# A change to a kernel

A Trainium2 kernel in raw Bass. Each change is traced through the code before it is run; then its result is given, and at the end why.

## The inputs

From the reference program:

~~~python
kernel_name = 'mk_seq_preln_d1_jaxref_r8_3473b1'
~~~

The reference program's inputs, by name, type and shape:

~~~text
L0_attn_tokens: float32 [16, 256, 128]
L0_attn_Wqg: float32 [128, 1280]
L0_attn_Wkv: float32 [128, 1280]
L0_attn_Wout: float32 [1024, 128]
L0_ffn_gate_kernel: float32 [128, 16]
L0_ffn_gate_bias: float32 [16]
L0_ffn_w_gate: float32 [16, 128, 64]
L0_ffn_w_up: float32 [16, 128, 64]
L0_ffn_w_down: float32 [16, 64, 128]
L0_ffn_sw_gate: float32 [128, 128]
L0_ffn_sw_up: float32 [128, 128]
L0_ffn_sw_down: float32 [128, 128]
~~~

## The kernel

This version passes the check below. Parts that the changes do not touch are left out, as marked.

~~~python
import math
from contextlib import ExitStack
import concourse.bass as bass
from concourse import mybir
F32 = mybir.dt.float32
F32R = mybir.dt.float32r
I32 = mybir.dt.int32
ALU = mybir.AluOpType
ACT = mybir.ActivationFunctionType
AX = mybir.AxisListType
P = 128
EPS_LN = 1e-5
# ... lines 13 to 17 left out
def kernel_body(nc, tokens, Wqg, Wkv, Wout, gate_kernel, gate_bias,
                               w_gate, w_up, w_down, sw_gate, sw_up, sw_down, out):
    B, N, D = tokens.shape
    E, _, M = w_gate.shape
    T = N // P
    DV = 64
    H = Wout.shape[0] // DV
    DK = Wqg.shape[1] // H - DV
    NP = H // 2
    EC = E // 2
    FC = EC + 1
    NG = 4
    EG = E // NG
    TOP_K = 4
    HK = H * DK
    HV = H * DV
    SLOTS = NP
    assert D == P and T == 2 and DK == 16 and 2 * M == P and 2 * DV == P and H == E == 16 and FC == 9
    SKIP = ("-", "skip", 0)
    FILL = [
# ... lines 38 to 42 left out
        [("O", "y", 0), ("O", "y", 1), ("L", "qk", 0)],
        [("F", "gu", 6), ("L", "qk", 1), ("L", "v", 0), ("F", "gu", 7)],
# ... lines 45 to 50 stand in the diff
             ("O", "rB", 0), ("O", "rB", 1), ("F", "cT", 0), ("F", "gu", 8), ("O", "rB", 2), ("O", "rB", 3), ("F", "cB", 0),
             ("O", "y", 0), ("F", "cB", 1), ("O", "y", 1), ("F", "cB", 2), ("F", "cB", 3), ("O", "x2T", 0), SKIP],
# ... lines 53 to 59 left out
    def fill(s):
        return ENDS.get(s, FILL)
    def order(s):
# ... lines 63 to 69 stand in the diff
        return (j - 1) % FC if b == B - 1 else j
# ... lines 71 to 76 left out
    def stages(s):
        on = {k for k, d in OFFSET.items() if k != "N" and 0 <= s + d < B}
        return on | {"N"} if on & {"P", "O"} else on
    FIRST_STEP, LAST_STEP = -2, B + 2
    with ExitStack() as ctx:
        def sb(name, shape, dt=F32):
            return ctx.enter_context(nc.sbuf_tensor(name, shape, dt))
        def sem(name):
            return ctx.enter_context(nc.semaphore(name))
        wqk = [sb(f"wqk_{k}", [P, 2 * HK], F32R) for k in ("hi", "lo")]
        wv = [sb(f"wv_{k}", [P, HV], F32R) for k in ("hi", "lo")]
        wg = [sb(f"wg_{k}", [P, HV], F32R) for k in ("hi", "lo")]
        weg = [sb(f"weg_{k}", [P, FC * P], F32R) for k in ("hi", "lo")]
        weu = [sb(f"weu_{k}", [P, FC * P], F32R) for k in ("hi", "lo")]
# ... lines 91 to 96 left out
        pick = sb("pick", [P, 3 * H])
        head16 = sb("head16", [P, 32])
        sel = sb("sel", [P, NP, P], F32R)
        lower = sb("lower", [P, NG, NG])
# ... lines 101 to 108 stand in the diff
        xh, xl = ([sb(f"{name}{q}", [P, N], F32R) for q in range(2)] for name in ("xh", "xl"))
        qk_parts = sb("qk_parts", [P, 2, 2, 2, N], F32R)
        qk_sq = sb("qk_sq", [P, 2, 2, N])
        qkt = [sb(f"qkt{q}", [P, 2, NP, N], F32R) for q in range(2)]
        qk_rows = [nc.dram_tensor(f"qk_rows{q}", [2 * 2 * NP * 2 * DK, N], F32, kind="Internal").ap() for q in range(2)]
        v = [sb(f"v{m}", [P, T, HV]) for m in range(3)]
        r = [sb(f"r{k}", [P, 2 * N]) for k in range(2)]
        p = [sb(f"p{k}", [P, 2 * N]) for k in range(4)]
# ... lines 117 to 124 stand in the diff
        xn2 = sb("xn2", [P, T, D])
# ... lines 126 to 131 stand in the diff
        def activations(b):
            return it_last if b == B - 1 else it
        o_sb = sb("o_sb", [P, T, D])
        st1, mv1 = sb("st1", [P, T, 6]), sb("mv1", [P, T, 2])
        st2, mv2 = sb("st2", [P, T, 6]), sb("mv2", [P, T, 2])
        minus_half = sb("minus_half", [P, 1])
        var1, rstd1 = sb("var1", [P, T]), sb("rstd1", [P, T])
# ... lines 139 to 142 left out
        ssqk = sb("ssqk", [P, T, 2 * H])
        n2 = ss[:, NS:]
        rk2, vs = sb("rk2", [P, T, H]), sb("vs", [P, T, H])
        rq2 = [sb(f"rq2_{q}", [P, T, H]) for q in range(2)]
# ... lines 147 to 154 left out
        ps_s = [ctx.enter_context(nc.psum_tensor(f"ps_s{k}", [P, 512], F32)) for k in range(2)]
        ps_a = ctx.enter_context(nc.psum_tensor("ps_a", [P, 512], F32))
        ps_d = ctx.enter_context(nc.psum_tensor("ps_d", [P, 512], F32))
        ps_f = [ctx.enter_context(nc.psum_tensor(f"ps_f{k}", [P, 512], F32)) for k in range(4)]
# ... lines 159 to 171 left out
        eq, comb = scratch(240, [T, NG, NG]), scratch(272, [T, E])
        repl = scratch(304, [T, EB])
# ... lines 174 to 180 stand in the diff
        out_stored = sem("out_stored")
        consts_pool, consts_dve = sem("consts_pool"), sem("consts_dve")
        w_hi, w_lo = sem("w_hi"), sem("w_lo")
        done = {k: sem(f"{k}_done") for k in JOBS}
        read = {k: sem(f"{k}_read") for k in JOBS}
        scores_done, values_done = sem("scores_done"), sem("values_done")
        relu_done, probs_done = sem("relu_done"), sem("probs_done")
# ... lines 188 to 193 stand in the diff
        n_ready, tanh_n, r_ready = sem("n_ready"), sem("tanh_n"), sem("r_ready")
        ln2_ready, x2h_ready = sem("ln2_ready"), sem("x2h_ready")
        silu_done, c_ready = sem("silu_done"), sem("c_ready")
        c_stored, c_spread, it_scaled, ch_t = sem("c_stored"), sem("c_spread"), sem("it_scaled"), sem("ch_t")
        pool_gated = sem("pool_gated")
        ch_l, ch_p, ch_o, ch_n, ch_f = (sem(f"ch_{k}") for k in "lponf")
# ... lines 200 to 206 left out
        def wait(eng, semaphore, value):
            if not isinstance(value, int) or value > 0:
                eng.wait_ge(semaphore, value)
# ... lines 210 to 215 stand in the diff
        def _(sp):
            def load_x(b, q):
                sp.dma_start(x_in[q][:], tokens[b].rearrange("(t p) d -> p t d", p=P)).then_inc(x_loaded[q], 16)
            load_x(0, 0)
# ... lines 220 to 239 stand in the diff
            def load_qk(q):
                rows = qk_rows[q].rearrange("(l a k e d) n -> l a e d k n", l=2, a=2, e=2, d=DK)
                both = qk_rows[q].rearrange("(l m e d) n -> l e d m n", l=2, e=2, d=DK)
                for e in range(2):
                    for slot in range(4):
                        at = 64 * e + DK * slot
                        dst = qkt[q][at:at + DK, :, :, :].bitcast(F32)
                        lq, lk = slot // 2, slot % 2
                        if lq == lk:
                            sp.dma_start(dst.rearrange("p a k n -> p (a k) n"), both[lq, e]).then_inc(qk_loaded[q], 16)
                        else:
                            sp.dma_start(dst[:, 0], rows[lq, 0, e]).then_inc(qk_loaded[q], 16)
                            sp.dma_start(dst[:, 1], rows[lk, 1, e]).then_inc(qk_loaded[q], 16)
# ... lines 253 to 261 left out
            def step(s, q, on, at):
# ... lines 263 to 266 left out
                if "A" in on:
                    wait(sp, read["y"], 2 * (s - 1))
                    sp.dma_start(x_res[q][:], tokens[s].rearrange("(t p) d -> p t d", p=P)).then_inc(x_back[q], 16)
                if "F" in on and at < B:
                    spread_combine(s - 2)
                if "L" in on:
                    b = s + 2
# ... lines 274 to 284 stand in the diff
        @block.gpsimd
        def _(pool):
            n = [0]
            def built(ins):
                n[0] += 1
                ins.then_inc(consts_pool, 1)
                pool.wait_ge(consts_pool, n[0])
            built(pool.memset(minus_half[:], -0.5))
# ... lines 293 to 316 stand in the diff
                for j in range(FC):
                    if gated_by_pool(b, j):
                        part = activations(b)[:, chunk(b, j), :]
                        pool.wait_ge(read["gu"], FC * b + j + 1)
                        pool.tensor_tensor(part, part, cb[:, j % NP, :], ALU.mult).then_inc(pool_gated, 1)
            def scale_values(b, half, ts):
                pool.wait_ge(vs_ready, b + 1)
                pool.wait_ge(read["v"], 4 * b + 4)
                for t in ts:
                    view = v[b % 3][:, t, half * 512:(half + 1) * 512].rearrange("p (h d) -> p h d", d=DV)
                    scale = vs[:, t, half * NP:(half + 1) * NP]
                    pool.tensor_tensor(view, view, broadcast(scale, [P, NP, DV], 2), ALU.mult).then_inc(v_normed, 1)
            def step(s, q, on, at):
                if at in (B, B + 1):
                    gate_up_copies(s - 2)
# ... lines 332 to 346 stand in the diff
                    if k == 6 and "O" in on:
                        pool.wait_ge(ch_n, 3 * s)
                        root(rstd2, var2, rstd2_ready)
                    if "F" in on and at < B and k in (5, 6, 7):
                        b = s - 2
                        for j in ((0, 1), (2,), (3,))[k - 5]:
# ... lines 353 to 355 left out
                            pool.tensor_tensor(part, part, cb[:, 2 * j:2 * j + 2, :], ALU.mult).then_inc(it_scaled, 1)
            run_flat(step)
# ... lines 358 to 375 stand in the diff
                    for t in range(T):
                        last = pe.transpose(ps[:, tok[t]], xn[:, t, :], ident[:])
                elif kind == "qk":
                    if j == 0:
                        pe.wait_ge(xh_ready, b + 1)
                        pe.wait_ge(read["xT"], b + 1)
# ... lines 382 to 387 stand in the diff
                elif kind == "g":
# ... lines 389 to 391 left out
                elif kind == "ones":
                    sums = []
# ... lines 394 to 471 left out
            def wait_for_bank(n, s, at):
                m, d = n - 4, 0
                while True:
# ... lines 475 to 477 left out
                    stage, kind, j = order(at + d)[m]
                    if stage in stages(at + d):
                        break
                    if at + d < FIRST_STEP:
                        return
# ... lines 483 to 490 stand in the diff
                            wait(pe, relu_done, 16 * b + 2 * k + e - 1)
                        rows = slice(64 * e, 64 * e + 64)
# ... lines 493 to 495 left out
                        if t == T - 1:
# ... lines 497 to 503 stand in the diff
                    for stage, kind, j in fill(at)[k]:
                        if kind == "y2" and at == B + 2:
# ... lines 506 to 508 left out
                        elif stage in on:
# ... lines 510 to 519 stand in the diff
                        if k in (0, 4):
# ... lines 521 to 532 left out
        def _(act):
            act.wait_ge(consts_pool, 1)
            act.activation(carrier2[:], minus_half[0:1, 0:1], ACT.Silu)
# ... lines 536 to 577 stand in the diff
                    act.wait_ge(done[kind], count)
                    act.activation(v[b % 3][:, j // 2, (j % 2) * 512:(j % 2 + 1) * 512], ps[:], ACT.Copy)
                    wait(act, sums_done, 4 * b + j - 1)
                    act.activation(squares_at(j), ps[:], ACT.Square).then_inc(read[kind], 1)
# ... lines 582 to 607 left out
                elif kind == "gu":
# ... lines 609 to 611 left out
                    act.activation(activations(b)[:, chunk(b, j), :], ps[:, 0:N], ACT.Silu).then_inc(silu_done, 1)
                    if gated_by_pool(b, j):
                        wait(act, pool_gated, gated_so_far(b, j) - NP)
                        act.activation(cb[:, j % NP, :], ps[:, N:2 * N], ACT.Copy).then_inc(read[kind], 1)
# ... lines 616 to 646 stand in the diff
            class Chain:
                def __init__(self, semaphore, per, b):
                    self.semaphore, self.per, self.b, self.n = semaphore, per, b, 0
                def __call__(self, ins, apart=False):
                    self.n += 1
                    assert self.n <= self.per
                    ins.then_inc(self.semaphore, 1)
                    dve.wait_ge(self.semaphore, self.b * self.per + self.n)
                    if apart:
                        dve.memset(carrier[:], 0.0)
                def end(self):
                    assert self.n == self.per, self.n
# ... lines 659 to 662 left out
            def newton(link):
                m, y, t = ss[:], roots, half_m[:]
                link(dve.tensor_tensor(t, m, y, ALU.mult))
                link(dve.scalar_tensor_tensor(out=t, in0=t, scalar=-0.5, in1=y, op0=ALU.mult, op1=ALU.mult))
                link(dve.scalar_tensor_tensor(out=y, in0=t, scalar=1.5, in1=y, op0=ALU.add, op1=ALU.mult))
            NORM_OPS, P_OPS, O_OPS, F_OPS = 11, 2, 4, 17
            def row_stats(link, x, st, mv, var):
                for t in range(T):
                    last = dve.bn_stats(st[:, t, :], x[:, t, :])
                link(last, apart=True)
                for t in range(T):
                    last = dve.bn_aggr(mv[:, t, :], st[:, t, :])
                link(last)
                link(dve.tensor_scalar(var[:], mv[:, :, 1], EPS_LN, None, ALU.add))
            copies = [0]
            def normed_rows(which, x, mv, rstd, dst, ready):
                seen = rstd_seen[which]
                copies[0] += 1
                dve.tensor_copy(seen, rstd[:]).then_inc(rstd_copied, 1)
                dve.wait_ge(rstd_copied, copies[0])
                for t in range(T):
                    last = dve.scalar_tensor_tensor(out=dst[:, t, :], in0=x[:, t, :], scalar=mv[:, t, 0:1],
                                                    in1=seen[:, t:t + 1].broadcast_to([P, D]),
                                                    op0=ALU.subtract, op1=ALU.mult)
                last.then_inc(ready, 1)
            n = [0]
            def built(ins):
                n[0] += 1
                ins.then_inc(consts_dve, 1)
                dve.wait_ge(consts_dve, n[0])
# ... lines 693 to 702 left out
                last = dve.memset(lower[:, g, 0:g], 1.0)
# ... lines 704 to 733 stand in the diff
                dve.wait_ge(read["v"], 4 * b + j + 1)
                dve.tensor_reduce(ssv[:, t, half * NP:(half + 1) * NP],
                                  squares_at(j).rearrange("p (h d) -> p h d", d=DV), AX.X, ALU.add)\
                   .then_inc(sums_done, 1)
            def head_sums(P_on, O_on, s):
                dve.wait_ge(done["nT"], s + 2)
                sums = bank[("nT", 0)][:, 0:T * 3 * H].rearrange("p (t h) -> p t h", t=T)
                if O_on:
                    last = dve.tensor_copy(n2.rearrange("p (t h) -> p t h", t=T), sums[:, :, 0:H])
                if P_on:
                    last = dve.tensor_scalar(ssqk[:], sums[:, :, H:3 * H], MIN_NORM2, None, ALU.max)
                last.then_inc(read["nT"], 1)
            def norms_start(link, P_on, O_on, s):
                if P_on:
                    dve.wait_ge(sums_done, 4 * s + 8)
                dve.wait_ge(read["nT"], s + 2)
                seed(link)
            def head_norms(link, b, c):
                c = c[:].rearrange("p t h -> p (t h)")
                link(dve.tensor_tensor(n_too, n2, rn2, ALU.mult))
# ... lines 754 to 763 stand in the diff
                dve.wait_ge(tanh_n, b + 1)
# ... lines 765 to 767 left out
            def split(link, dst, src, ready):
                hi = dst[:, :, 0, :]
# ... lines 770 to 825 left out
            def step(s, q, on, at):
# ... lines 827 to 837 left out
                        dve.tensor_tensor(part, bank[("gu", c)][:, N:2 * N], part, ALU.mult).then_inc(read["gu"], 1)
# ... lines 839 to 843 left out
                        dve.tensor_tensor(part, bank[("rB", j)][:].rearrange("p (c n) -> p c n", n=N), part, ALU.mult)\
# ... lines 845 to 860 left out
                        dve.tensor_tensor(o_sb[:, t, :], bank[("y2", t)][:, 0:D], x1[pq][:, t, :], ALU.add)\
# ... lines 862 to 871 left out
                def gated_heads(k):
                    if ("A" in on and k > 0) or (O and k == 0):
                        pair, ab = (k - 1, s) if k > 0 else (NP - 1, b)
                        dve.wait_ge(a2_done, 8 * ab + pair + 1)
                        dve.wait_ge(gate_ready, 4 * ab + pair // 2 + 1)
                        part = heads3[ab % 3][:, pair, :]
                        dve.tensor_tensor(part, ps_a[:, 0:N], part, ALU.mult).then_inc(aw_done, 1)
# ... lines 879 to 895 left out
                    dve.tensor_tensor(x2l[:], bank[("x2T", 0)][:, 0:N], x2h[:].bitcast(F32), ALU.subtract)\
# ... lines 897 to 926 left out
                def last_experts():
# ... lines 928 to 936 left out
                    gate_up([7])
# ... lines 938 to 943 stand in the diff
                    return last_experts()
                for k in range(SLOTS):
# ... lines 946 to 980 left out
                    if k == 3:
# ... lines 982 to 987 left out
                        if L_on:
# ... lines 989 to 996 stand in the diff
                        if O:
# ... lines 998 to 1000 left out
                        gated_heads(k)
# ... lines 1002 to 1017 stand in the diff
                            residual_row(1)
# ... lines 1019 to 1024 stand in the diff
                        gated_heads(k)
                        if F:
# ... lines 1027 to 1034 stand in the diff
                            second_norm()
                        if F:
# ... lines 1037 to 1063 left out
~~~

## The check

Each version is built for the chip and then run in the instruction-level simulator with its race detector on. The run must end, and the outputs must be finite and agree with the reference within bounds. A version can fail by a data race, a semaphore race, a deadlock, NaN or inf, wrong values, a read of memory that it has not written, or a refusal by the build. The simulator fills memory that was never written with NaN and refuses most reads of bytes that still belong to an earlier tile.

## Change 1, to the kernel above

~~~diff
--- before.py
+++ after.py
@@ -45,6 +45,26 @@
         [("L", "v", 1), ("F", "gu", 8), ("O", "x2T", 0), ("L", "v", 2), SKIP, SKIP],
     ]
     ENDS = {
+        -2: [
+            [("L", "xT", 0)], [("L", "qk", 0), ("L", "qk", 1), ("L", "v", 0)], [("L", "qs", 0), ("L", "ks", 0)],
+            [("L", "v", 1), SKIP], [], [], [], [],
+        ],
+        -1: [
+            [("N", "ones", 0), ("P", "v", 2)], [("P", "v", 3), ("N", "nT", 0)], [("P", "qs", 1), ("P", "ks", 1)],
+            [("L", "xT", 0), ("P", "g", 0)], [], [], [], [],
+        ],
+        0: [
+            [("A", "qs", 2), ("A", "ks", 2), ("A", "g", 1)], [("A", "qs", 3), ("A", "ks", 3), ("P", "qk", 0)],
+            [("P", "qk", 1), ("P", "v", 0), ("A", "g", 2)], [("P", "v", 1), ("P", "v", 2), ("A", "g", 3)],
+            [("P", "v", 3), ("N", "ones", 0), ("L", "xT", 0)], [("N", "nT", 0), ("L", "qk", 0), ("L", "qk", 1)],
+            [("P", "g", 0), ("L", "v", 0), ("P", "g", 1)], [("L", "v", 1), ("L", "v", 2), SKIP],
+        ],
+        1: [
+            [("A", "g", 2), ("P", "v", 3), ("N", "ones", 0)], [("N", "nT", 0), ("A", "g", 3)], [("F", "gu", 0), ("P", "g", 0), ("P", "g", 1)],
+            [("P", "g", 2), ("O", "rT", 0)], [("O", "rB", 0), ("O", "rB", 1), ("O", "rB", 2), ("L", "xT", 0), ("O", "rB", 3)],
+            [("P", "g", 3), ("O", "y", 0), ("O", "y", 1), ("L", "qk", 0)], [("L", "qk", 1), ("L", "v", 0)],
+            [("L", "v", 1), ("O", "x2T", 0), ("L", "v", 2)],
+        ],
         B: [
             [("F", "lg", 0), ("N", "ones", 0), ("D", "y2", 0), ("N", "nT", 0), ("D", "y2", 1), ("F", "gu", 0), ("F", "gu", 1),
              ("F", "gu", 2), ("F", "gu", 3), ("F", "gu", 4), ("F", "gu", 5), ("O", "rT", 0), ("F", "gu", 6), ("F", "gu", 7),
@@ -63,7 +83,7 @@
         return [job for slot in fill(s) for job in slot]
     assert all(len(plan) == SLOTS and sum(len(slot) for slot in plan) % 4 == 0 for plan in (FILL, *ENDS.values()))
     OFFSET = {"L": 2, "P": 1, "N": 1, "A": 0, "O": -1, "F": -2, "D": -3}
-    JOBS = {"xT": 1, "qk": 2, "v": 4, "g": 4, "ones": 1, "nT": 1, "rT": 1, "rB": 4, "y": 2,
+    JOBS = {"xT": 1, "qk": 2, "qs": NP // 2, "ks": NP // 2, "v": 4, "g": 4, "ones": 1, "nT": 1, "rT": 1, "rB": 4, "y": 2,
             "x2T": 1, "lg": 1, "gu": FC, "cD": 1, "cT": 1, "cB": 4, "y2": 2}
     BY_DMA = B - 2
     def chunk(b, j):
@@ -101,8 +121,7 @@
         big = sb("big", [P, 4 * NP * N])
         a2 = big[:, 0:NP * N].rearrange("p (c n) -> p c n", n=N)
         heads3 = [big[:, m * NP * N:(m + 1) * NP * N].rearrange("p (c n) -> p c n", n=N) for m in (1, 2, 3)]
-        raw_experts = 4 * NP * N - 2 * FC * P
-        assert 2 * (HK + HV) <= 2 * NP * N <= raw_experts
+        assert 2 * (HK + HV) <= 2 * NP * N
         x_in = [sb(f"x_in{q}", [P, T, D]) for q in range(2)]
         x_res = [sb(f"x_res{q}", [P, T, D]) for q in range(2)]
         xn = sb("xn", [P, T, D])
@@ -117,8 +136,9 @@
         rs = sb("rs", [P, T, 2, H])
         rt, ct = sb("rt", [P, N], F32R), sb("ct", [P, N], F32R)
         sq = sb("sq", [P, 2 * 512])
-        selraw = sq[:, 0:NP * P].rearrange("p (c n) -> p c n", n=P)
+        selraw = big[:, 3 * NP * N:3 * NP * N + NP * P].rearrange("p (c n) -> p c n", n=P)
         comb_rows, ctr, cb = sb("comb_rows", [P, T, E]), sb("ctr", [E, N]), sb("cb", [P, NP, N])
+        qk_spread = qkt[1][:, 0].rearrange("p (a l c) n -> p a l (c n)", a=2, l=2)
         c_rows = nc.dram_tensor("c_rows", [2, NP * N], F32, kind="Internal").ap()
         x1 = [sb(f"x1_{q}", [P, T, D]) for q in range(2)]
         n2row = sb("n2row", [P, N])
@@ -126,6 +146,8 @@
         x2t = xn2[:].rearrange("p t d -> p (t d)")
         x2h, x2l = sb("x2h", [P, N], F32R), sb("x2l", [P, N], F32R)
         it = sb("it", [P, FC, N])
+        raw_experts = it[:].rearrange("p c n -> p (c n)")
+        assert FC * N == 2 * FC * P
         cs = sb("cs", [P, T, 2, E])
         it_last = big[:, 2 * NP * N:2 * NP * N + FC * N].rearrange("p (c n) -> p c n", n=N)
         assert (B - 1) % 3 == 0
@@ -174,7 +196,8 @@
         bank = {}
         def place_banks(s):
             bank.clear()
-            bank.update({job[1:]: ps_f[n % 4] for n, job in enumerate(order(s)) if job != SKIP})
+            for n, job in enumerate(order(s)):
+                bank[job] = bank[job[1:]] = ps_f[n % 4]
         x_loaded, x_back = ([sem(f"{name}{q}") for q in range(2)] for name in ("x_loaded", "x_back"))
         w_loaded = [sem(f"w_loaded{k}") for k in range(4)]
         c_loaded = sem("c_loaded")
@@ -188,6 +211,7 @@
         a2_done, aw_done = sem("a2_done"), sem("aw_done")
         ln1_ready, xh_ready, rstd1_ready, rstd2_ready = sem("ln1_ready"), sem("xh_ready"), sem("rstd1_ready"), sem("rstd2_ready")
         qk_squared = sem("qk_squared")
+        wg_low, high_copied = sem("wg_low"), sem("high_copied")
         qk_stored, qk_loaded = [sem(f"qk_stored{q}") for q in range(2)], [sem(f"qk_loaded{q}") for q in range(2)]
         sums_done, vs_ready, v_normed = sem("sums_done"), sem("vs_ready"), sem("v_normed")
         gate_ready = sem("gate_ready")
@@ -210,6 +234,10 @@
         def broadcast(ap, shape, at):
             return ap.unsqueeze(at).broadcast_to(shape)
         QK_LOADS = 12 * 16
+        def moved_by_dma(b):
+            return (b + 1) // 2
+        def low_parts_alone(b):
+            return b in (1, 2)
         def squares_at(j):
             return sq[:, (j % 2) * 512:(j % 2 + 1) * 512]
         @block.sync
@@ -220,20 +248,20 @@
             sp.dma_start(big[:, 0:HK + HV], Wqg).then_inc(w_loaded[0], 16)
             sp.dma_start(big[:, HK + HV:2 * (HK + HV)], Wkv).then_inc(w_loaded[3], 16)
             load_x(1, 1)
-            base = raw_experts
-            for w, sw in ((w_gate, sw_gate), (w_up, sw_up)):
-                k = 1 if w is w_gate else 2
-                sp.dma_start(big[:, base:base + E * M].rearrange("p (e m) -> p e m", m=M),
-                             w.rearrange("e h m -> h e m")).then_inc(w_loaded[k], 16)
-                sp.dma_start(big[:, base + E * M:base + FC * P], sw).then_inc(w_loaded[k], 16)
-                base += FC * P
             sp.dma_start(wout[:], Wout.rearrange("(c p) n -> p c n", p=P)).then_inc(c_loaded, 16)
             sp.dma_start(wdown[:, 0:EC, :], w_down.rearrange("(c e) m h -> (e m) c h", e=2)).then_inc(c_loaded, 16)
             sp.dma_start(wdown[:, EC, :], sw_down).then_inc(c_loaded, 16)
             sp.dma_start(wroute[:], gate_kernel).then_inc(c_loaded, 16)
             sp.dma_start(bias[:], gate_bias.rearrange("(a e) -> a e", a=1).broadcast_to([P, E])).then_inc(c_loaded, 16)
+            def load_experts():
+                base = 0
+                for k, w, sw in ((1, w_gate, sw_gate), (2, w_up, sw_up)):
+                    sp.dma_start(raw_experts[:, base:base + E * M].rearrange("p (e m) -> p e m", m=M),
+                                 w.rearrange("e h m -> h e m")).then_inc(w_loaded[k], 16)
+                    sp.dma_start(raw_experts[:, base + E * M:base + FC * P], sw).then_inc(w_loaded[k], 16)
+                    base += FC * P
             def store_qk(b, q):
-                wait(sp, qk_loaded[q], (b - q) * (QK_LOADS // 2))
+                wait(sp, qk_loaded[q], moved_by_dma(b - 2) * QK_LOADS)
                 rows = qk_rows[q].rearrange("(l p) n -> p l n", p=P)
                 sp.dma_start(rows, qk_parts[:].rearrange("p l a c n -> p (l a c) n").bitcast(F32))\
                   .then_inc(qk_stored[q], 16)
@@ -274,11 +302,14 @@
                     if b + 2 < B:
                         sp.wait_ge(ln1_ready, b + 1)
                         load_x(b + 2, q)
-                    sp.wait_ge(read["qk"], 2 * b + 2)
-                    store_qk(b, q)
-                    sp.wait_ge(qk_stored[q], (b - q) * 8 + 16)
-                    wait(sp, scores_done, 16 * (b - 1))
-                    load_qk(q)
+                    if b > 0:
+                        sp.wait_ge(read["qk"], 2 * b + 2)
+                        store_qk(b, q)
+                        sp.wait_ge(qk_stored[q], moved_by_dma(b) * 16)
+                        wait(sp, scores_done, 16 * (b - 1))
+                        load_qk(q)
+                    if b == 1:
+                        load_experts()
             for s in range(FIRST_STEP, LAST_STEP + 1):
                 step(s, s % 2, stages(s), s)
             sp.wait_ge(out_stored, 16 * B)
@@ -293,24 +324,40 @@
             built(pool.memset(ident[:], 0.0))
             built(pool.affine_select(out=ident[:], in_=ident[:], compare_op=ALU.not_equal, fill=1.0, base=0,
                                      pattern=[[-1, P]], channel_multiplier=1))
-            def tables():
+            built(pool.memset(pick[:], 0.0))
+            view = pick[:, 0:H].rearrange("p (a j e) -> p a j e", j=4, e=2)
+            built(pool.affine_select(out=view, in_=view, compare_op=ALU.not_equal, fill=1.0, base=0,
+                                     pattern=[[-2, 2], [-32, 4], [-1, 2]], channel_multiplier=1))
+            view = pick[:, H:3 * H].rearrange("p (c j) -> p c j", j=8)
+            built(pool.affine_select(out=view, in_=view, compare_op=ALU.not_equal, fill=1.0, base=-8,
+                                     pattern=[[-32, 4], [-1, 8]], channel_multiplier=1))
+            built(pool.memset(head16[:], 1.0))
+            built(pool.affine_select(out=head16[:], in_=head16[:], compare_op=ALU.is_ge, fill=0.0, base=8 * DK,
+                                     pattern=[[-DK, 32]], channel_multiplier=1))
+            built(pool.affine_select(out=head16[:], in_=head16[:], compare_op=ALU.is_ge, fill=0.0, base=DK - 1 - 8 * DK,
+                                     pattern=[[DK, 32]], channel_multiplier=-1))
+            built(pool.memset(qkt[1][:, 0].bitcast(F32), 0.0))
+            for a in range(2):
+                for l in range(2):
+                    view = qk_spread[:, a, l].rearrange("p (m k d) -> p m k d", k=4, d=DK)
+                    view = view[:, :, 2 * l:2 * l + 2] if a == 0 else view[:, :, l::2]
+                    built(pool.affine_select(out=view, in_=view.bitcast(F32), compare_op=ALU.not_equal, fill=1.0, base=0,
+                                             pattern=[[-DK, 2 * NG], [0, 2], [-1, DK]], channel_multiplier=1))
+            def select_table():
                 built(pool.memset(selraw, 0.0))
                 for part in range(2):
                     view = selraw.rearrange("k c (e m) -> k c e m", e=2)
                     built(pool.affine_select(out=view, in_=view, compare_op=ALU.not_equal, fill=1.0, base=-H * part,
                                              pattern=[[-2, NP], [-1, 2], [0, DV]], channel_multiplier=1))
-                built(pool.memset(pick[:], 0.0))
-                view = pick[:, 0:H].rearrange("p (a j e) -> p a j e", j=4, e=2)
-                built(pool.affine_select(out=view, in_=view, compare_op=ALU.not_equal, fill=1.0, base=0,
-                                         pattern=[[-2, 2], [-32, 4], [-1, 2]], channel_multiplier=1))
-                view = pick[:, H:3 * H].rearrange("p (c j) -> p c j", j=8)
-                built(pool.affine_select(out=view, in_=view, compare_op=ALU.not_equal, fill=1.0, base=-8,
-                                         pattern=[[-32, 4], [-1, 8]], channel_multiplier=1))
-                built(pool.memset(head16[:], 1.0))
-                built(pool.affine_select(out=head16[:], in_=head16[:], compare_op=ALU.is_ge, fill=0.0, base=8 * DK,
-                                         pattern=[[-DK, 32]], channel_multiplier=1))
-                built(pool.affine_select(out=head16[:], in_=head16[:], compare_op=ALU.is_ge, fill=0.0, base=DK - 1 - 8 * DK,
-                                         pattern=[[DK, 32]], channel_multiplier=-1))
+            def low_gate_weights():
+                pool.wait_ge(w_hi, 4)
+                hi, lo = (w[:].rearrange("p (h c) -> p h c", c=DV) for w in wg)
+                pool.tensor_tensor(lo, big[:, 0:HK + HV].rearrange("p (h c) -> p h c", h=H)[:, :, DK:], hi.bitcast(F32),
+                                   ALU.subtract).then_inc(wg_low, 1)
+            def square(s, h):
+                wait(pool, values_done, 8 * s + (h - 4) // 2 + 1)
+                pool.wait_ge(relu_done, 16 * s + h + 1)
+                pool.tensor_tensor(p[h % 4][:], r[h % 2][:], r[h % 2][:], ALU.mult).then_inc(probs_done, 1)
             def root(dst, src, ready):
                 pool.tensor_tensor(dst[:], src[:], minus_half[:].broadcast_to([P, T]), ALU.pow).then_inc(ready, 1)
             def gate_up_copies(b):
@@ -332,15 +379,17 @@
                 for k in range(SLOTS):
                     if "A" in on:
                         for h in (2 * k, 2 * k + 1):
-                            wait(pool, values_done, 8 * s + (h - 4) // 2 + 1)
-                            pool.wait_ge(relu_done, 16 * s + h + 1)
-                            pool.tensor_tensor(p[h % 4][:], r[h % 2][:], r[h % 2][:], ALU.mult).then_inc(probs_done, 1)
-                    if k == 1 and "L" in on:
+                            if (at, k) != (0, 0):
+                                square(s, h)
+                    if k == (0 if at < 0 else 1) and "L" in on:
                         pool.wait_ge(ch_l, 3 * (s + 3))
                         root(rstd1, var1, rstd1_ready)
-                    if k == 1 and at == FIRST_STEP:
-                        tables()
-                    if "P" in on and k == 4:
+                    if (at, k) == (-1, 1):
+                        select_table()
+                        square(0, 0)
+                        square(0, 1)
+                        low_gate_weights()
+                    if "P" in on and k == (7 if at == 0 else 4):
                         scale_values(s + 1, 0, (0, 1))
                     if "A" in on and k in (0, 1):
                         scale_values(s, 1, (k,))
@@ -358,18 +407,20 @@
         @block.tensor
         def _(pe):
             pe.wait_ge(consts_pool, 3)
-            weights = {"qk": 2, "v": 3, "g": 4, "gu": 6, "lg": 7, "y": 7, "y2": 7}
+            weights = {"qk": 2, "v": 3, "lg": 4, "y": 4, "y2": 4, "gu": 6}
             def three(dst, stat, mov):
                 pe.matmul(dst, stat[0], mov[0], start=True, stop=False)
                 pe.matmul(dst, stat[0], mov[1], start=False, stop=False)
                 return pe.matmul(dst, stat[1], mov[0], start=False, stop=True)
             def filler(stage, kind, j, s, q, on, at):
                 b = s + OFFSET[stage]
-                ps = bank[(kind, j)]
+                ps = bank[(stage, kind, j)]
                 pb = 1 - q
-                xb = q if stage == "L" else pb
+                xb = b % 2
                 if at < 3 and kind in weights:
-                    pe.wait_ge(w_lo, weights[kind])
+                    pe.wait_ge(w_lo, j + 1 if kind == "qk" else weights[kind])
+                if at < 3 and kind == "g":
+                    pe.wait_ge(wg_low, 1)
                 tok = [slice(t * P, (t + 1) * P) for t in range(T)]
                 if kind == "xT":
                     pe.wait_ge(ln1_ready, b + 1)
@@ -382,6 +433,16 @@
                     for c in range(2):
                         cols = slice(j * HK + c * P, j * HK + (c + 1) * P)
                         last = three(ps[:, c * N:(c + 1) * N], (wqk[0][:, cols], wqk[1][:, cols]), (xh[xb][:], xl[xb][:]))
+                elif kind in ("qs", "ks"):
+                    a, m = 0 if kind == "qs" else 1, 2 * j
+                    if j == 0:
+                        pe.wait_ge(consts_pool, 14)
+                        pe.wait_ge(read["qk"], 2)
+                    for c in range(2):
+                        rows = slice((m + c) % NG * P, ((m + c) % NG + 1) * P)
+                        for l in range(2):
+                            last = pe.matmul(ps[:, c * N:(c + 1) * N], qk_spread[:, a, l, rows],
+                                             qk_parts[:, l, a, (m + c) // NG, :], start=(l == 0), stop=(l == 1))
                 elif kind == "v":
                     half = slice((j % 2) * 512, (j % 2 + 1) * 512)
                     last = three(ps[:, :], (xh[xb][:, tok[j // 2]], xl[xb][:, tok[j // 2]]), (wv[0][:, half], wv[1][:, half]))
@@ -483,8 +544,11 @@
                     m -= 4
                 wait(pe, read[kind], nth(kind, s + d + OFFSET[stage]) * JOBS[kind] + j + 1)
             def scores(b, q, k):
-                if k == 0:
-                    pe.wait_ge(qk_loaded[q], (b - q) * (QK_LOADS // 2) + QK_LOADS)
+                if b == 0 and k % 2 == 0:
+                    pe.wait_ge(read["qs"], k // 2 + 1)
+                    pe.wait_ge(read["ks"], k // 2 + 1)
+                elif k == 0:
+                    pe.wait_ge(qk_loaded[q], moved_by_dma(b) * QK_LOADS)
                 for t in range(T):
                     for e in range(2):
                         if t == 0:
@@ -497,7 +561,8 @@
                             last.then_inc(scores_done, 1)
             def step(s, q, on, at):
                 if at == FIRST_STEP + 1:
-                    pe.wait_ge(consts_pool, 12)
+                    pe.wait_ge(consts_pool, 9)
+                if at == 1:
                     pe.wait_ge(consts_dve, 3)
                 n = 0
                 for k in range(SLOTS):
@@ -510,10 +575,12 @@
                             wait_for_bank(n, s, at)
                             filler(stage, kind, j, s, q, on, at)
                         n += 1
+                    if (at, k) == (FIRST_STEP, 2):
+                        scores(0, 0, 0)
                     if k < SLOTS - 1:
                         if "A" in on:
                             scores(s, q, k + 1)
-                    elif "A" in stages(at + 1):
+                    elif "A" in stages(at + 1) and at >= 0:
                         scores(s + 1, 1 - q, 0)
                     if "A" in on:
                         wait(pe, aw_done, 8 * s + k)
@@ -536,42 +603,51 @@
             act.wait_ge(w_loaded[0], 16)
             gq = big[:, 0:HK + HV].rearrange("p (h c) -> p h c", h=H)
             kv = big[:, HK + HV:2 * (HK + HV)].rearrange("p (h c) -> p h c", h=H)
-            base = raw_experts
             def heads(w, c):
                 return w.rearrange("p (h c) -> p h c", c=c)
             act.activation(heads(wqk[0][:, 0:HK], DK), gq[:, :, 0:DK], ACT.Copy).then_inc(w_hi, 1)
-            act.wait_ge(w_loaded[3], 16)
-            act.activation(heads(wqk[0][:, HK:2 * HK], DK), kv[:, :, 0:DK], ACT.Copy).then_inc(w_hi, 1)
-            def value_weights():
+            def key_value_weights():
+                act.wait_ge(w_loaded[3], 16)
+                act.activation(heads(wqk[0][:, HK:2 * HK], DK), kv[:, :, 0:DK], ACT.Copy).then_inc(w_hi, 1)
                 act.activation(heads(wv[0][:], DV), kv[:, :, DK:], ACT.Copy).then_inc(w_hi, 1)
+            def gate_weights():
                 act.activation(heads(wg[0][:], DV), gq[:, :, DK:], ACT.Copy).then_inc(w_hi, 1)
-                act.wait_ge(consts_dve, 3)
             def expert_weights():
                 act.wait_ge(w_loaded[1], 32)
-                act.activation(weg[0][:], big[:, base:base + FC * P], ACT.Copy).then_inc(w_hi, 1)
+                act.activation(weg[0][:], raw_experts[:, 0:FC * P], ACT.Copy).then_inc(w_hi, 1)
                 act.wait_ge(w_loaded[2], 32)
-                act.activation(weu[0][:], big[:, base + FC * P:base + 2 * FC * P], ACT.Copy).then_inc(w_hi, 1)
-            def gates(j, s, q):
-                b = s + 1
+                act.activation(weu[0][:], raw_experts[:, FC * P:2 * FC * P], ACT.Copy).then_inc(w_hi, 1)
+            def rectify(s, k):
+                for h in (2 * k, 2 * k + 1):
+                    wait(act, probs_done, 16 * s + h - 1)
+                    act.wait_ge(scores_done, 16 * s + h + 1)
+                    act.activation(r[h % 2][:], ps_s[h % 2][:], ACT.Relu).then_inc(relu_done, 1)
+            def gates(stage, j, s):
+                b = s + OFFSET[stage]
                 dst = heads3[b % 3][:, 2 * j:2 * j + 2, :]
                 act.wait_ge(read["g"], 4 * b + j + 1)
                 act.activation(dst, dst, ACT.Tanh).then_inc(gate_ready, 1)
             def evacuate(stage, kind, j, s, q):
                 b = s + OFFSET[stage]
                 pq = 1 - q
-                ps = bank[(kind, j)]
+                ps = bank[(stage, kind, j)]
                 count = nth(kind, b) * JOBS[kind] + j + 1
                 if kind == "xT":
                     wait(act, done["g"], 4 * (b - 1))
                     act.wait_ge(done[kind], count)
-                    act.activation(xh[q][:], ps[:, 0:N], ACT.Copy).then_inc(xh_ready, 1)
+                    act.activation(xh[b % 2][:], ps[:, 0:N], ACT.Copy).then_inc(xh_ready, 1)
                 elif kind == "qk":
-                    wait(act, qk_stored[pq], (b - pq) * 8 + 8)
+                    whole = ps[:].rearrange("p (c n) -> p c n", n=N)
+                    if not low_parts_alone(b):
+                        wait(act, qk_stored[1 - b % 2], moved_by_dma(b - 1) * 16)
+                        act.wait_ge(done[kind], count)
+                        act.activation(qk_parts[:, 0, j, :, :], whole, ACT.Copy)
                     act.wait_ge(done[kind], count)
-                    whole = ps[:].rearrange("p (c n) -> p c n", n=N)
-                    act.activation(qk_parts[:, 0, j, :, :], whole, ACT.Copy)
                     wait(act, done["ones"], b)
                     act.activation(qk_sq[:, j, :, :], whole, ACT.Square).then_inc(qk_squared, 1)
+                elif kind == "qs":
+                    act.wait_ge(done[kind], count)
+                    act.activation(qkt[0][:, 0, 2 * j:2 * j + 2, :], ps[:].rearrange("p (c n) -> p c n", n=N), ACT.Copy)                       .then_inc(read[kind], 1)
                 elif kind == "v":
                     if j == 0:
                         wait(act, values_done, 8 * (b - 2))
@@ -616,31 +692,36 @@
             def step(s, q, on, at):
                 for k in range(SLOTS):
                     if "A" in on:
-                        for h in (2 * k, 2 * k + 1):
-                            wait(act, probs_done, 16 * s + h - 1)
-                            act.wait_ge(scores_done, 16 * s + h + 1)
-                            act.activation(r[h % 2][:], ps_s[h % 2][:], ACT.Relu).then_inc(relu_done, 1)
+                        if (at, k) != (0, 0):
+                            rectify(s, k)
                     if ("A" in on and k > 0) or ("O" in on and k == 0):
                         pair, b = (k - 1, s) if k > 0 else (NP - 1, s - 1)
                         if pair == 0:
-                            wait(act, done["ones"], s + 2)
                             if at == 0:
-                                act.wait_ge(w_lo, 4)
+                                act.wait_ge(w_lo, 3)
+                                act.wait_ge(wg_low, 1)
+                            else:
+                                wait(act, done["ones"], s + 2)
                         act.wait_ge(values_done, 8 * b + pair + 1)
                         act.activation(a2[:, pair, :], ps_a[:, 0:N], ACT.Square).then_inc(a2_done, 1)
-                    if at == -1 and k == 4:
+                    if at == 1 and k == 4:
                         expert_weights()
                     for stage, kind, j in fill(at)[k]:
                         if stage in on:
                             evacuate(stage, kind, j, s, q)
-                        if (kind, j) == ("qk", 1) and at == FIRST_STEP:
-                            value_weights()
+                            if kind == "g" and stage == "A":
+                                gates(stage, j, s)
+                        if (kind, j) == ("xT", 0) and at == FIRST_STEP:
+                            key_value_weights()
+                        if (kind, j) == ("v", 3) and at == FIRST_STEP + 1:
+                            rectify(0, 0)
+                            gate_weights()
                         if (kind, j) == ("gu", 2 if at == B else 0) and "O" in on:
                             act.wait_ge(n_ready, s)
                             act.activation(nn[:], nn[:], ACT.Tanh).then_inc(tanh_n, 1)
                     for stage, kind, j in fill(at)[k - 1] if k > 0 else ():
-                        if kind == "g" and stage in on:
-                            gates(j, s, q)
+                        if kind == "g" and stage in on and stage == "P":
+                            gates(stage, j, s)
             run_flat(step)
         @block.vector
         def _(dve):
@@ -704,30 +785,39 @@
             built(last)
             gq = big[:, 0:HK + HV].rearrange("p (h c) -> p h c", h=H)
             kv = big[:, HK + HV:2 * (HK + HV)].rearrange("p (h c) -> p h c", h=H)
-            base = raw_experts
             def rest(k, w, raw, c):
                 dve.wait_ge(w_hi, k)
                 lo, hi = w[1], w[0]
                 if c:
                     lo, hi = lo.rearrange("p (h c) -> p h c", c=c), hi.rearrange("p (h c) -> p h c", c=c)
                 dve.tensor_tensor(lo, raw, hi.bitcast(F32), ALU.subtract).then_inc(w_lo, 1)
-            def query_key_weights():
-                rest(1, [w[:, 0:HK] for w in wqk], gq[:, :, 0:DK], DK)
-                rest(2, [w[:, HK:2 * HK] for w in wqk], kv[:, :, 0:DK], DK)
-            def value_weights():
-                rest(3, [w[:] for w in wv], kv[:, :, DK:], DV)
-                rest(4, [w[:] for w in wg], gq[:, :, DK:], DV)
-                dve.wait_ge(w_lo, 4)
-                dve.wait_ge(consts_pool, 12)
+            def select_table():
+                dve.wait_ge(consts_pool, 17)
                 built(dve.tensor_copy(sel[:], selraw))
             def expert_weights():
-                rest(5, [w[:] for w in weg], big[:, base:base + FC * P], 0)
-                rest(6, [w[:] for w in weu], big[:, base + FC * P:base + 2 * FC * P], 0)
+                rest(5, [w[:] for w in weg], raw_experts[:, 0:FC * P], 0)
+                rest(6, [w[:] for w in weu], raw_experts[:, FC * P:2 * FC * P], 0)
+            def route_bias():
                 dve.wait_ge(c_loaded, 80)
                 dve.tensor_scalar(bias_too, bias[:], 0.5, None, ALU.add).then_inc(w_lo, 1)
-            def low_parts(j, b):
+                dve.wait_ge(w_lo, 4)
+            def spread_keys(j):
+                dve.wait_ge(done["ks"], j + 1)
+                dve.tensor_copy(qkt[0][:, 1, 2 * j:2 * j + 2, :], bank[("ks", j)][:].rearrange("p (c n) -> p c n", n=N))                   .then_inc(read["ks"], 1)
+            def low_parts(j, b, stage="L"):
+                ps = bank[(stage, "qk", j)]
+                if low_parts_alone(b):
+                    if b == 1:
+                        dve.wait_ge(done["qs"], NP // 2)
+                        dve.wait_ge(done["ks"], NP // 2)
+                    else:
+                        dve.wait_ge(qk_stored[1], 16)
+                    dve.wait_ge(qk_squared, 2 * b + j + 1)
+                    dve.tensor_copy(qk_parts[:, 0, j, :, :], ps[:].rearrange("p (c n) -> p c n", n=N))\
+                       .then_inc(high_copied, 1)
+                    dve.wait_ge(high_copied, 2 * b - 2 + j + 1)
                 dve.wait_ge(qk_squared, 2 * b + j + 1)
-                dve.tensor_tensor(qk_parts[:, 1, j, :, :], bank[("qk", j)][:].rearrange("p (c n) -> p c n", n=N),
+                dve.tensor_tensor(qk_parts[:, 1, j, :, :], ps[:].rearrange("p (c n) -> p c n", n=N),
                                   qk_parts[:, 0, j, :, :].bitcast(F32), ALU.subtract).then_inc(read["qk"], 1)
             def sums(j, b):
                 t, half = divmod(j, 2)
@@ -754,10 +844,13 @@
                 dve.tensor_tensor(nn[:], n_too, c, ALU.mult).then_inc(n_ready, 1)
                 link(dve.scalar_tensor_tensor(out=bound, in0=c, scalar=INV_EPS, in1=rn2, op0=ALU.mult, op1=ALU.min))
                 dve.wait_ge(n_ready, b + 1)
+            def query_key_norms(link, c):
+                dve.reciprocal(c[:], ssqk[:, :, 0:H])
+                link(dve.reciprocal(rk2[:], ssqk[:, :, H:2 * H]))
             def value_scales(link, b, c):
                 link(dve.tensor_scalar(rnv, rnv, INV_EPS, None, ALU.min))
-                dve.reciprocal(c[:], ssqk[:, :, 0:H])
-                link(dve.reciprocal(rk2[:], ssqk[:, :, H:2 * H]))
+                if b > 0:
+                    query_key_norms(link, c)
                 wait(dve, v_normed, 4 * b)
                 dve.tensor_tensor(vs[:], rnv, rk2[:], ALU.mult).then_inc(vs_ready, 1)
             def head_scales(link, b):
@@ -938,6 +1031,90 @@
                     scale_hidden([2])
                     gate_up([8])
                     scale_hidden([3])
+                def low_x():
+                    dve.wait_ge(xh_ready, s + 3)
+                    dve.tensor_tensor(xl[q][:], bank[("xT", 0)][:, 0:N], xh[q][:].bitcast(F32), ALU.subtract)\
+                       .then_inc(read["xT"], 1)
+                def row_norms():
+                    wait(dve, done["xT"], s + 2)
+                    dve.wait_ge(rstd1_ready, s + 3)
+                    normed_rows(1, x_in[q], mv1, rstd1, xn, ln1_ready)
+                def later_rows(link):
+                    dve.wait_ge(x_loaded[1 - q], 16)
+                    row_stats(link, x_in[1 - q], st1, mv1, var1)
+                    link.end()
+                def first_step():
+                    dve.wait_ge(x_loaded[q], 16)
+                    row_stats(link_l, x_in[q], st1, mv1, var1)
+                    link_l.end()
+                    row_norms()
+                    rest(1, [w[:, 0:HK] for w in wqk], gq[:, :, 0:DK], DK)
+                    low_x()
+                    rest(2, [w[:, HK:2 * HK] for w in wqk], kv[:, :, 0:DK], DK)
+                    rest(3, [w[:] for w in wv], kv[:, :, DK:], DV)
+                    low_parts(0, 0)
+                    low_parts(1, 0)
+                    later_rows(Chain(ch_l, 3, 1))
+                    spread_keys(0)
+                    sums(0, 0)
+                    sums(1, 0)
+                def second_step():
+                    row_norms()
+                    head_sums(True, False, s)
+                    dve.wait_ge(read["nT"], 1)
+                    query_key_norms(link_p, rq2[pq])
+                    sums(2, 0)
+                    sums(3, 0)
+                    norms_start(link_norms, True, False, s)
+                    newton(link_norms)
+                    newton(link_norms)
+                    newton(link_norms)
+                    value_scales(link_p, 0, rq2[pq])
+                    link_p.end()
+                    spread_keys(1)
+                    low_x()
+                def first_heads():
+                    spread_keys(2)
+                    gated_heads(1)
+                    later_stats()
+                    spread_keys(3)
+                    low_parts(0, 1, "P")
+                    gated_heads(2)
+                    low_parts(1, 1, "P")
+                    sums(0, 1)
+                    gated_heads(3)
+                    sums(1, 1)
+                    sums(2, 1)
+                    row_norms()
+                    gated_heads(4)
+                    sums(3, 1)
+                    low_x()
+                    select_table()
+                    gated_heads(5)
+                    head_sums(True, False, s)
+                    low_parts(0, 2)
+                    low_parts(1, 2)
+                    norms_start(link_norms, True, False, s)
+                    newton(link_norms)
+                    gated_heads(6)
+                    newton(link_norms)
+                    newton(link_norms)
+                    value_scales(link_p, 1, rq2[pq])
+                    link_p.end()
+                    sums(0, 2)
+                    gated_heads(7)
+                    sums(1, 2)
+                def later_stats():
+                    dve.wait_ge(x_loaded[q], (s + 2 - q) * 8 + 16)
+                    row_stats(link_l, x_in[q], st1, mv1, var1)
+                    link_l.end()
+                    route_bias()
+                if at == FIRST_STEP:
+                    return first_step()
+                if at == FIRST_STEP + 1:
+                    return second_step()
+                if at == 0:
+                    return first_heads()
                 if at == B:
                     return last_heads()
                 if at == B + 1:
@@ -989,8 +1166,6 @@
                             wait(dve, done["xT"], s + 2)
                             dve.wait_ge(rstd1_ready, s + 3)
                             normed_rows(1, x_in[q], mv1, rstd1, xn, ln1_ready)
-                        if at == FIRST_STEP:
-                            query_key_weights()
                         if F:
                             gate_up([4])
                     if k == 4:
@@ -1002,16 +1177,11 @@
                         if O:
                             scale_heads([2])
                         if L_on:
-                            dve.wait_ge(xh_ready, s + 3)
-                            dve.tensor_tensor(xl[q][:], bank[("xT", 0)][:, 0:N], xh[q][:].bitcast(F32), ALU.subtract)\
-                               .then_inc(read["xT"], 1)
+                            low_x()
                         if O:
                             scale_heads([3])
                     if k == 5:
                         gated_heads(k)
-                        if at == -1:
-                            expert_weights()
-                            dve.wait_ge(w_lo, 7)
                         if O:
                             dve.wait_ge(x_back[pq], (b - pq) * 8 + 16)
                             residual_row(0)
@@ -1019,6 +1189,8 @@
                             dve.wait_ge(read["y"], 2 * b + 2)
                             row_stats(link_n, x1[pq], st2, mv2, var2)
                             link_n.end()
+                        if at == 1:
+                            expert_weights()
                         if L_on:
                             low_parts(0, s + 2)
                     if k == 6:
@@ -1027,8 +1199,6 @@
                             gate_up([6])
                         if L_on:
                             low_parts(1, s + 2)
-                        if at == FIRST_STEP:
-                            value_weights()
                         if L_on:
                             sums(0, s + 2)
                         if O:
~~~

### Trace

1. The hunks, in order.
- `ENDS` gains plans for steps -2, -1, 0 and 1, with new jobs "qs" and "ks"; `JOBS` gives each a count of 4.
- `raw_experts` moves from `big` to `it`; `selraw` moves from `sq` to `big[:, 6144:7168]`, inside `heads3[2]`.
- `qk_spread` is a new F32R view of `qkt[1][:, 0]`. `bank` is also keyed by stage. `wg_low` and `high_copied` are new semaphores.
- SP: `load_experts` runs at b == 1; batch 0 skips the DRAM round trip; the counts use `moved_by_dma`.
- Pool: the tables are built first, then `qk_spread`; `select_table`, `square(0, 0..1)` and `low_gate_weights` run at step -1.
- PE: new `w_lo` thresholds, the spread matmuls, an early `scores(0, 0, 0)`.
- ACT: the weight copies are regrouped, "qs" is evacuated, and the wait on `done["ones"]` is dropped at step 0.
- DVE: new `first_step`, `second_step`, `first_heads`; `expert_weights` moves to step 1.

2. Plan lengths. Step -2 has 1+3+2+2 = 8 jobs, step -1 has 8. Step 0 has 3 × 8 = 24. Step 1 has 3+2+3+2+5+4+2+3 = 24. All are multiples of 4, so the assert holds.

3. Semaphore totals. `consts_pool` counts 3 (through `ident`), 6 (`pick`), 9 (`head16`), 10 (memset), 14 (four selects) and 17 (`select_table`); the waits 9, 14 and 17 match. `w_lo` rises with `rest(1..3)` to 3, `route_bias` to 4 and the experts to 5 and 6, which fits `weights`. `w_hi` runs q, k, v, g, gate, up as 1 to 6. `moved_by_dma` gives 1, 1, 2 for b = 1, 2, 3: parity 1 stores batches 1 and 3, parity 0 begins at batch 2. `high_copied` is waited at 1, 2 (b = 1) and 3, 4 (b = 2), as incremented.

4. `qk_spread` as an operand. It is [P, 2, 2, 512] and `rows` reaches at most 512. `built(pool.memset(qkt[1][:, 0].bitcast(F32), 0.0))` writes all 2048 columns before the selects, each followed by a wait. The selects write `out=view` in F32R while reading an F32 bitcast; the Trainium skill does not say whether GpSimd may write float32r or whether a matmul may consume bytes that a plain F32 memset left. Each matmul output is 256 columns with `start=(l == 0)`, and group c = 0 ends before c = 1 starts.

5. Is `qkt[1]` overwritten while it is still the table? `load_qk(1)` for b = 1 follows `sp.wait_ge(read["qk"], 4)`. That count comes from `low_parts(1, 1, "P")`, which for b == 1 waits `done["qs"]` and `done["ks"]` at 4, so every spread matmul has finished. The same two waits guard the overwrite of `qk_parts[:, 0]`; for b == 2 the guard is `qk_stored[1]` at 16.

6. Step -2 in sequence. PE: xT needs `ln1_ready` 1; Pool now roots at k == 0. qk0 needs `w_lo` 1 and `read["xT"]` 1, qk1 needs `w_lo` 2, v0 needs 3; DVE issues `rest(1)`, `low_x`, `rest(2)`, `rest(3)` in that order, and ACT runs `key_value_weights` after the xT evacuation. qs0 and ks0 wait `read["qk"]` 2. `scores(0, 0, 0)` waits `read["qs"]` 1 (ACT) and `read["ks"]` 1 (`spread_keys(0)`), both fed by jobs already issued. v1 takes bank 6 % 4 = 2, freed by `read["qk"]` 2. `later_rows` rewrites `var1` after `row_norms` saw `rstd1_ready` 1. No cycle appears.

7. Step -1. The banks are ones 0, v2 1, v3 2, nT 3, qs1 0, ks1 1, xT 2, g0 3. ACT's v2 evacuation waits `sums_done` 1 and v3 waits 2, both from `first_step`. After v3 come `rectify(0, 0)` and `gate_weights` (`w_hi` 4). Pool squares heads 0 and 1, then raises `wg_low`, which PE's g0 needs. The ("L", "xT") job waits `ln1_ready` 2 from the first line of `second_step`. DVE reaches `spread_keys(1)` after `sums(3, 0)`, which needs only ACT's v3. `link_p` counts 1 in `query_key_norms` and 1 in `value_scales` with b = 0, equal to `P_OPS` 2. `scale_values(0, 0)` at Pool's k == 4 follows.

8. Who last touches `big` before new writers? `a2` covers columns 0 to 2047, over `gq` (0 to 1279) and part of `kv` (1280 to 2559). ACT waits `w_lo` 3 and `wg_low` 1 before its first `a2` write; `w_lo` 3 implies `w_hi` 3 and `wg_low` implies `w_hi` 4, so all readers are done. `heads3[0]` starts at 2048, over the tail of `kv`; its first writer follows `done["g"]` 1, behind PE's `w_lo` 3 wait for "v". `selraw` is read by DVE's `select_table` in `first_heads`; `heads3[2]` is first written for batch 2 at step 1, k == 2, after ("P", "v", 3) and "nT" of step 1. ACT's v3 evacuation there waits `sums_done` 4·2+3−1 = 10, which DVE gives at `sums(1, 2)`, after `built(dve.tensor_copy(sel[:], selraw))`. The "g" evacuation lines are left out, but either engine is past that point.

9. Step 0 bank releases against DVE order. Jobs 0 to 23 rotate over four banks. qk0 (job 5) waits on ks2, released first in `first_heads`. v0 (job 7) waits on qs3; g2 (job 8) on ks3; v1 (job 9) on `read["qk"]` 3; v2 (job 10) on 4. DVE's `gated_heads(1)` needs `gate_ready` 1; step -1 k == 4 runs `gates("P", 0)`. `gated_heads(3)` needs 2, `gated_heads(5)` 3 and `gated_heads(7)` 4, given by the "A" gates at k = 0, 2, 3. `low_parts(0, 1, "P")` needs ks3, issued in PE slot 1 before values of pair 1, and `gated_heads(1)` precedes it. ("L", "xT") in slot 4 needs `ln1_ready` 3, which DVE gives after `sums(2, 1)` (v2, slot 3); Pool's root at k == 1 needs `ch_l` 9 from `later_stats`, ahead of anything that depends on it. ACT's `done["ones"]` ≥ 2 for batch 2 is issued in slot 4, before qk in slot 5. `low_parts(0, 2)` needs SP's store, which needs `read["qk"]` 4 only. `load_qk(1)` waits `scores_done` 0; `load_qk(0)` for b = 2 waits 16. The chain stays acyclic.

10. Stale `bank` keys. In step 0 "qk" j appears under both "P" and "L", and `low_parts` passes the stage. "v" is read from PSUM by ACT through the staged key. SKIP jobs only add unused keys.

11. `xh[1]` and ACT's pair of v instructions. Batch 1 uses `xb` = 1 under "P", and batch 2 writes `xh[0]` behind `done["g"]` 4, issued in slot 3 of step 0. Batch 3 at step 1 waits 8, issued in slot 3 of step 1 ahead of the xT evacuation; ("P", "g", 3) there is batch 2's. For batch 2 the qk bank is read by ACT's Square, then by DVE after `qk_squared`, never together.

12. `it` as staging. The DMAs are issued in step -1, `expert_weights` reads at step 1, and the first Silu write follows `done["gu"]`, behind `w_lo` 6. In step 1 the ("F", "gu", 0) entry is off and only triggers the Tanh, which waits `n_ready` 1; the DVE lines for step 1 that give it are left out.

13. Weighing. No printed line shows a certain fault. The riskiest new access is the overwrite of `qkt[1]` by `load_qk(1)`, closed by `dve.wait_ge(done["ks"], NP // 2)` through `read["qk"]` 4. What remains possible is an unordered access in step 1, whose new job order meets DVE code that is left out, then a refusal of the F32R select. A pass is expected.

Verdict before the run: it passes the check (chance of passing: 62 in 100).

### Result

The version passed the check.

## Why change 1 passed

A near version failed with a data race:

~~~text
PsumBankConflict: PSUM bank conflict (core 0): DVE READ(ps_f1) and the earlier Activation READ(ps_f1) both use PSUM bank 5, partitions 0-31, and nothing orders them: the earlier instruction is Activation instruction #34 and engine DVE is only synchronized with Activation instructions through #32.
Prior Instruction I-7199 : ACT Activation wait:S[ones_done]>=1 out=[dt.float32@qk_sq_set:[[1024, 128], [1, 512]]] in=[dt.float32@ps_f1_set:[[512, 128], [1, 512]], 0, 1, 0] func=ActivationFunctionType.Square  update:S[qk_squared]++1
[cut]
~~~

From that version to this one:

~~~diff
--- before.py
+++ after.py
@@ -813,5 +813,5 @@
                     else:
                         dve.wait_ge(qk_stored[1], 16)
-                    dve.wait_ge(done["qk"], 2 * b + j + 1)
+                    dve.wait_ge(qk_squared, 2 * b + j + 1)
                     dve.tensor_copy(qk_parts[:, 0, j, :, :], ps[:].rearrange("p (c n) -> p c n", n=N))\
                        .then_inc(high_copied, 1)
~~~

The change adds a new reader of the "qk" PSUM bank. For batches 1 and 2 (`low_parts_alone`), ACT no longer copies the high part; DVE does it with `dve.tensor_copy(qk_parts[:, 0, j, :, :], ps[:]...)`, while ACT still reads the same bank for the Square into `qk_sq`.

The line that keeps it right is `dve.wait_ge(qk_squared, 2 * b + j + 1)` ahead of that copy. `qk_squared` is incremented by the Square itself, so for b = 1 the values 3 and 4 mean ACT has left the bank.

The near version waited on `done["qk"]` there, which says only that PE wrote the bank. Both engines were then released by the same count. The message names ACT's Square (I-7199, `ps_f1`, `wait:S[ones_done]>=1`, hence b = 1). In step 0, ("P", "qk", 0) is job 5, and 5 % 4 = 1 gives `ps_f[1]`. The DVE instruction is cut from the message, but the one line that differs is the wait ahead of the copy, and the other DVE read in `low_parts`, the subtract, stands behind `qk_squared` in both versions.

The rule is in the message and in the Trainium skill, "PSUM — Partial Sum Buffer": two engines on one bank and quadrant collide, reads against reads included, with an error status and wrong data measured on trn2.

The trace in hindsight. Step 11 decided it: the qk bank is read "by ACT's Square, then by DVE after `qk_squared`". It said so for batch 2 only; the near version failed on batch 1, which the same line closes. Step 13 named another access as riskiest.

Step 11 is false in placing `done["g"]` 8 in slot 3 of step 1: counts 5 and 6 come in step 0, and ("A", "g", 2) and ("A", "g", 3) give 7 and 8 in slots 0 and 1 of step 1. That is still ahead of the xT job in slot 4, so the conclusion holds.

Steps 8, 12 and 13 rested on left-out lines ("g" evacuation, DVE's step 1). The result settles, for the build and simulator, the F32R select of step 4 and the order of step 1; the chip is not run.

To carry over. When a PSUM evacuation moves from one engine to another while the first still reads the bank, check that the two engines' reads are ordered against each other (here the new read waits on a semaphore raised by the other reader's instruction), not only each after the matmul's completion count.
